# Moving the first output chunk of each later unit's weight mixing from the tensor engine to the vector engine, with new operand loads, eviction split and semaphore counts

A Trainium2 kernel in raw Bass, reviewed for correctness before it was run.

## The reference

~~~python
import numpy as np
import jax
import jax.numpy as jnp
def _softmax(x, axis=-1):
    return jax.nn.softmax(x, axis=axis)
def _gelu(x):
    return jax.nn.gelu(x, approximate=True)
def _silu(x):
    return jax.nn.silu(x)
def _sigmoid(x):
    return jax.nn.sigmoid(x)
def _layernorm(x, axis=-1, eps=1e-05):
    m = jnp.mean(x, axis=axis, keepdims=True)
    v = jnp.var(x, axis=axis, keepdims=True)
    return (x - m) / jnp.sqrt(v + eps)
def _scatter_add(tgt, idx, src, axis=0):
    return tgt.at[idx].add(src)
def _segment_sum(src, seg, n):
    return jax.ops.segment_sum(src, seg, n)
kernel_name = 'mk_cond_resid_d1_seqx_r2_b8e4bc'
def setup_inputs(seed: int=0):
    np.random.seed(seed)
    _w = jnp.asarray
    def _rec_inputs():
        import jax
        import jax.numpy as jnp
        _rk = jax.random.key(seed)
        x = 7.22e-05 + 1 * jax.random.normal(jax.random.fold_in(_rk, 1), (128, 128, 512), jnp.float32)
        _lenS = 128 - jax.random.randint(jax.random.fold_in(_rk, 7), (128,), 0, max(1, 128 // 4) + 1, jnp.int32)
        _lenS2 = 128 - jax.random.randint(jax.random.fold_in(_rk, 8), (128,), 0, max(1, 128 // 4) + 1, jnp.int32)
        cond_8 = jax.random.uniform(jax.random.fold_in(_rk, 11), (128, 8), jnp.float32, 0.0, 0.999837)
        return (x, cond_8)
    x, cond_8 = _rec_inputs()
    def _L0_cond_setup():
        import jax, jax.numpy as jnp
        import numpy as np
        key = jax.random.key(seed)
        k1, k2, k3, k4, k5 = jax.random.split(key, 5)
        B, N, T, O, G = (32, 128, 512, 512, 8)
        x = jax.random.normal(k1, (B, N, T), dtype=jnp.float32)
        y = jax.random.uniform(k2, (B, G), dtype=jnp.float32)
        weight = jax.random.normal(k3, (G, O, T), dtype=jnp.float32) * (1.0 / np.sqrt(T))
        mask = jax.random.uniform(k4, (O, T), dtype=jnp.float32)
        bias = jax.random.normal(k5, (O,), dtype=jnp.float32)
        return {'x': x, 'y': y, 'weight': weight, 'mask': mask, 'bias': bias}
    _L0_cond_all = _L0_cond_setup()
    _L0_cond_in = {k: v for k, v in _L0_cond_all.items() if k in ('weight', 'mask', 'bias')}
    del _L0_cond_all
    return {'x': x, 'cond_8': cond_8, 'L0_cond_weight': _L0_cond_in['weight'], 'L0_cond_mask': _L0_cond_in['mask'], 'L0_cond_bias': _L0_cond_in['bias']}
def reference(x, cond_8, L0_cond_weight, L0_cond_mask, L0_cond_bias):
    import jax
    import jax.numpy as jnp
    def _L0_cond_ref(x, y, weight, mask, bias):
        import jax, jax.numpy as jnp
        import numpy as np
        masked_w = weight * mask[None, :, :]
        w_bot = jnp.einsum('bg,got->bot', y, masked_w)
        return jnp.einsum('bnt,bot->bno', x, w_bot) + bias
    x = x + _L0_cond_ref(x, cond_8, L0_cond_weight, L0_cond_mask, L0_cond_bias)
    return x
_drawn_inputs = setup_inputs
def setup_inputs(seed=0):
    import zlib
    import numpy as np
    out = dict(_drawn_inputs(seed))
    spreads = {}
    factors = {}
    for name, (base, spread) in spreads.items():
        noise = np.random.default_rng([zlib.crc32(name.encode()), seed]).standard_normal(out[name].shape)
        drawn = base * np.exp(spread * noise) if base else spread * noise
        out[name] = jnp.asarray(drawn.astype(out[name].dtype))
    for name, factor in factors.items():
        out[name] = (out[name] * factor).astype(out[name].dtype)
    return out
~~~

## The kernel before

This version passed the check below.

~~~python
import concourse.bass as bass
from concourse import mybir
from contextlib import ExitStack
P = 128
NB, NN, NT, NO, NG = 128, 128, 512, 512, 8
W = 32
SL = 256
SLICES = NO // SL
WINDOWS = NB // W
KT = NT // P
UNITS = WINDOWS * SLICES
GB = 2
GROUPS = W // GB
STEPS = UNITS * GROUPS
CO = 16
CS = SL // CO
BURSTS = UNITS * CS
TR = 32
TO = TR // NG
TILES = P // TR
BANK = 512
BANKS = 8
assert CS == GROUPS
XRING = 10
MASKN = 2
OUTB = 6
WARM = 2
HALF = CS // 2
EARLY = GROUPS // 2
SOON = 3
PIECES = [(0, _g, 0, HALF) for _g in range(EARLY)] + [(0, _g, HALF, CS) for _g in range(EARLY)]
PIECES += [(0, _g, 0, CS) for _g in range(EARLY, GROUPS)]
for _u in range(1, UNITS):
    PIECES += [(_u, 0, 0, HALF), (_u, 0, HALF, CS)] + [(_u, _g, 0, CS) for _g in range(1, GROUPS)]
LAST = len(PIECES) - 1
ENDING = ((0, 0, SL), (1, 0, SL // 2), (1, SL // 2, SL))
DONE_WITH = {(_u, _g): _m for _m, (_u, _g, _, _) in enumerate(PIECES)}
def bursts_before(m):
    if m < EARLY:
        return {2: (8, 9), 4: (10, 11), 6: (12, 13), 7: (14, 15)}.get(m, ())
    u, g, c, _ = PIECES[m]
    n = u * GROUPS + g
    pairs = n and n % 2 == 0 and (u == 0 or c == 0) and n + CS - 1 < BURSTS
    return (n + CS - 2, n + CS - 1) if pairs else ()
AHEAD = {1, 3, 5, 7, 8, 10, 12, 14}
OWN_X = 2 * EARLY + GROUPS - EARLY
X_LEAD = 4
TAKEN = [(_b, _j) for _b in range(HALF) for _j in range(TILES)]
for _m in range(LAST + 1):
    TAKEN += [(_b, _j) for _b in bursts_before(_m) for _j in range(TILES)] + [(_m, None)]
TAKEN += [(LAST + _i, None) for _i in range(1, len(ENDING))]
BANK_OF = {_key: _i for _i, _key in enumerate(TAKEN)}
def on_vector(b, j):
    return j == 3 or j == 1 and b not in BY_VECTOR[:2]
def parts_of(b):
    if b == HALF - 2:
        return tuple((b, j, 0, SOON if j else GROUPS) for j in range(TILES))
    if b == HALF - 1:
        return (tuple((b, j, 0, SOON) for j in range(TILES)) +
                tuple((b - 1, j, SOON, GROUPS) for j in range(1, TILES)) +
                tuple((b, j, SOON, GROUPS) for j in range(TILES)))
    if b % CS < CS - 1:
        return tuple((b, j, 0, GROUPS) for j in range(TILES))
    return tuple((b, j, at, end) for at, end in ((0, SOON), (SOON, GROUPS)) for j in range(TILES))
BY_VECTOR = (0, 1, 3)
BY_POOL = tuple(_c for _c in range(CS) if _c not in BY_VECTOR)
DONE, _count = {}, [0, 0]
for _b in range(BURSTS):
    for _a, _j, _, _g in parts_of(_b):
        _count[on_vector(_a, _j)] += 1
        DONE[_a, _j, _g] = _count[on_vector(_a, _j)]
LAST_UNIT = (WINDOWS - 1) * GROUPS
LOAD_W_AT = {LAST_UNIT - GROUPS + 14 + _c // 2 * 3: _c for _c in range(0, CS, 2)}
def cond_resid_kernel(nc: bass.Bass, x, xn, w, mask, bias, yblk, eye, out):
    fp32 = mybir.dt.float32
    bf16 = mybir.dt.bfloat16
    ALU = mybir.AluOpType
    ACT = mybir.ActivationFunctionType
    ctx = ExitStack()
    with ctx:
        def sb(name, shape, dt):
            return ctx.enter_context(nc.sbuf_tensor(name, shape, dt))
        def sem(name):
            return ctx.enter_context(nc.semaphore(name))
        wbot = sb("wbot", [P, CS * GROUPS * KT * GB * CO], fp32)
        sums = wbot[:, :].rearrange("p (i q k h o) -> p i q k h o", i=CS, q=GROUPS, k=KT, h=GB)
        wm = sb("wm", [P, CS, NT], fp32)
        xs = sb("xs", [P, XRING, GB, KT, NN], fp32)
        staged = sb("staged", [P, OUTB, BANK], fp32)
        mask_sb = sb("mask_sb", [P, MASKN, NT], fp32)
        bias_sb = sb("bias_sb", [P, NO], fp32)
        y_sb = sb("y_sb", [P, WINDOWS, W * TO], fp32)
        eye_sb = sb("eye_sb", [P, P // CO + 1, P], bf16)
        ones_sb = eye_sb[:, P // CO, :]
        first_mask = xs[:, 2:2 + CS // 2, :, :, :].rearrange("p a b k n -> p (a b) (k n)")
        ps = [ctx.enter_context(nc.psum_tensor(f"ps{i}", [P, BANK], fp32)) for i in range(BANKS)]
        s_zeros = sem("s_zeros")
        s_y = sem("s_y")
        s_y_rest = sem("s_y_rest")
        s_blank = sem("s_blank")
        s_eye = sem("s_eye")
        s_bias = sem("s_bias")
        s_w = [sem(f"s_w{i}") for i in range(CS)]
        s_mask = [sem(f"s_mask{i}") for i in range(CS)]
        s_mul_v = sem("s_mul_v")
        s_mul_p = sem("s_mul_p")
        s_x = [sem(f"s_x{i}") for i in range(XRING)]
        s_xn = [sem(f"s_xn{i}") for i in range(OUTB)]
        s_xb = sem("s_xb")
        s_s1 = sem("s_s1")
        s_ev_v = sem("s_ev_v")
        s_ev_a = sem("s_ev_a")
        s_s2 = sem("s_s2")
        s_o = sem("s_o")
        s_out = [sem(f"s_out{i}") for i in range(OUTB)]
        block = ctx.enter_context(nc.Block())
        def tile_ready(eng, b, j):
            eng.wait_ge(s_s1, b * TILES + j + 1)
            if b >= CS:
                u, c = divmod(b, CS)
                eng.wait_ge(s_s2, DONE_WITH[u - 1, c] + 1)
        def tile_place(b, j, first, end):
            u, c = divmod(b, CS)
            o = slice(j * TO, (j + 1) * TO)
            if u % 2:
                return sums[:, first:end, c, :, :, o].rearrange("p g k h o -> p (k h) g o")
            return sums[:, c, first:end, :, :, o].rearrange("p g k h o -> p (k h) g o")
        def tile_sums(b, j, first, end):
            return ps[BANK_OF[b, j] % BANKS][:, :].rearrange("p (a g o) -> p a g o", g=GROUPS, o=TO)[:, :, first:end, :]
        def tile_evicted(eng, b, j, end):
            eng.wait_ge(s_ev_v if on_vector(b, j) else s_ev_a, DONE[b, j, end])
        def masked(eng, s, c):
            if s == 0 and c in BY_VECTOR:
                eng.wait_ge(s_mul_v, BY_VECTOR.index(c) + 1)
            else:
                eng.wait_ge(s_mul_p, len(BY_POOL) + c + 1 if s else BY_POOL.index(c) + 1)
        def multiply_mask(eng, s, c):
            lead = LEAD[c] if s == 0 else c - c % 2
            eng.wait_ge(s_w[lead], 16 * (s + 1))
            eng.wait_ge(s_mask[lead], 16 * (s + 1))
            by = first_mask[:, c, :] if s == 0 else mask_sb[:, c % MASKN, :]
            return eng.tensor_tensor(wm[:, c, :], wm[:, c, :], by, ALU.mult)
        def rows_of(array, m):
            u, g, c, end = PIECES[m]
            return array[u * GROUPS + g, :, c * CO * GB:end * CO * GB]
        def staged_of(m):
            u, g, c, end = PIECES[m]
            return staged[:, m % OUTB, 0:(end - c) * CO * GB]
        def stored(eng, m):
            eng.wait_ge(s_out[m % OUTB], 16 * (m // OUTB + 1))
        @block.sync
        def _(eng):
            def load_w(s, c, count):
                if s:
                    eng.wait_ge(s_s1, ((WINDOWS * s - 1) * CS + c + count) * TILES)
                eng.dma_start(wm[:, c:c + count, :], w[s, :, c:c + count, :]).then_inc(s_w[c], 16)
                if s:
                    if c >= MASKN:
                        masked(eng, s, c - 1)
                    eng.dma_start(mask_sb[:, 0:count, :], mask[s, :, c:c + count, :]).then_inc(s_mask[c], 16)
                elif c:
                    eng.dma_start(first_mask[:, c:c + count, :], mask[s, :, c:c + count, :]).then_inc(s_mask[c], 16)
            def load_x(n):
                if n >= XRING:
                    eng.wait_ge(s_s2, DONE_WITH[divmod(n - XRING, GROUPS)] + 1)
                elif n >= 2:
                    masked(eng, 0, n * 2 - 4)
                    masked(eng, 0, n * 2 - 3)
                u, g = divmod(n, GROUPS)
                eng.dma_start(xs[:, n % XRING, :, :, :], x[u % WINDOWS * GROUPS + g]).then_inc(s_x[n % XRING], 16)
            def load_xn(m):
                stored(eng, m - OUTB)
                eng.dma_start(staged_of(m), rows_of(xn, m)).then_inc(s_xn[m % OUTB], 16)
            for c in range(HALF):
                load_w(0, c, 1)
            load_x(0)
            load_x(1)
            load_w(0, 8, 2)
            load_x(2)
            load_x(3)
            load_w(0, 10, 2)
            load_x(4)
            load_x(5)
            load_w(0, 12, 2)
            load_x(6)
            load_w(0, 14, 2)
            for n in range(7, XRING):
                load_x(n)
            ahead = OWN_X
            for n in range(XRING, STEPS):
                end = DONE_WITH[divmod(n - XRING, GROUPS)] + X_LEAD + 1
                for m in range(ahead, end):
                    load_xn(m)
                ahead = max(ahead, end)
                load_x(n)
                if n in LOAD_W_AT:
                    load_w(1, LOAD_W_AT[n], 2)
            for m in range(ahead, LAST + 1):
                load_xn(m)
        @block.scalar
        def _(eng):
            def evict(behind):
                for b, j, first, end in parts_of(behind):
                    if not on_vector(b, j):
                        tile_ready(eng, b, j)
                        eng.activation(tile_place(b, j, first, end), tile_sums(b, j, first, end),
                                       ACT.Copy).then_inc(s_ev_a, 1)
            def store_out(m):
                eng.wait_ge(s_o, m + 1)
                eng.dma_start(rows_of(out, m), staged_of(m)).then_inc(s_out[m % OUTB], 16)
            def store_last():
                for i, (h, o, end) in enumerate(ENDING):
                    eng.wait_ge(s_o, LAST + i + 1)
                    eng.dma_start(out[STEPS - 1, :, h * SL + o:h * SL + end],
                                  staged[:, LAST % OUTB, h * SL + o:h * SL + end]).then_inc(s_out[LAST % OUTB], 16)
            eng.dma_start(first_mask[:, 0, :], mask[0, :, 0, :]).then_inc(s_mask[0], 16)
            eng.dma_start(y_sb[:, 0, :], yblk[0]).then_inc(s_y, 16)
            eng.wait_ge(s_blank, 1)
            for j in range(TILES):
                eng.dma_start(eye_sb[j * TR:j * TR + TO, :, :].rearrange("p v t -> p (v t)").bitcast(fp32),
                              eye[j]).then_inc(s_eye, 16)
            for b in range(HALF):
                evict(b)
                if b == HALF - 3:
                    eng.dma_start(bias_sb[:, :], bass.AP(tensor=bias.tensor, offset=bias.offset,
                                                         ap=[[0, P], [1, NO]])).then_inc(s_bias, 16)
            kept = 0
            for m in range(LAST + 1):
                if m == 5:
                    eng.dma_start(y_sb[:, 1:WINDOWS, :],
                                  yblk[1:WINDOWS].rearrange("w p c -> p w c")).then_inc(s_y_rest, 16)
                for i, b in enumerate(bursts_before(m)):
                    evict(b)
                    if i == 0:
                        for t in range(kept, m):
                            store_out(t)
                        kept = m
                if m - kept >= 2:
                    for t in range(kept, m):
                        store_out(t)
                    kept = m
            for t in range(kept, LAST):
                store_out(t)
            store_last()
            for i in range(OUTB):
                count = len(range(i, LAST + 1, OUTB)) + (len(ENDING) - 1 if i == LAST % OUTB else 0)
                eng.wait_ge(s_out[i], 16 * count)
        @block.gpsimd
        def _(eng):
            eng.memset(eye_sb[:, :, :].rearrange("p v t -> p (v t)").bitcast(fp32), 0.0).then_inc(s_blank, 1)
            for s in range(SLICES):
                for c in range(CS) if s else BY_POOL:
                    multiply_mask(eng, s, c).then_inc(s_mul_p, 1)
        @block.vector
        def _(eng):
            def evict(behind):
                for b, j, first, end in parts_of(behind):
                    if on_vector(b, j):
                        tile_ready(eng, b, j)
                        eng.tensor_copy(tile_place(b, j, first, end), tile_sums(b, j, first, end)).then_inc(s_ev_v, 1)
            def bias_of(m):
                u, g, c, end = PIECES[m]
                o = u // WINDOWS * SL + c * CO
                width = (end - c) * CO
                return bias_sb[:, o:o + width].unsqueeze(1).to_broadcast([P, GB, width])
            def by_batch(at):
                return at.rearrange("p (b o) -> p b o", b=GB)
            def add_bias_to_x(m):
                slot = m % OUTB
                eng.wait_ge(s_xn[slot], 16 * len(range(m, OWN_X - 1, -OUTB)))
                eng.tensor_tensor(by_batch(staged_of(m)), by_batch(staged_of(m)), bias_of(m), ALU.add).then_inc(s_xb, 1)
            def add_sums(m):
                if m == 0:
                    eng.wait_ge(s_bias, 16)
                if m >= OWN_X:
                    eng.wait_ge(s_xb, m - OWN_X + 1)
                elif m >= OUTB:
                    stored(eng, m - OUTB)
                if m < LAST:
                    eng.wait_ge(s_s2, m + 1)
                    at = by_batch(staged_of(m))
                    total = ps[BANK_OF[m, None] % BANKS][:, 0:staged_of(m).shape[1]]
                    eng.tensor_tensor(at, by_batch(total), at if m >= OWN_X else bias_of(m), ALU.add).then_inc(s_o, 1)
                    return
                for i, (h, o, end) in enumerate(ENDING):
                    at = staged_of(m)[:, h * SL + o:h * SL + end]
                    eng.wait_ge(s_s2, m + i + 1)
                    eng.tensor_tensor(at, ps[BANK_OF[m + i, None] % BANKS][:, 0:end - o], at, ALU.add).then_inc(s_o, 1)
            eng.memset(staged[:, 0, :], 0.0).then_inc(s_zeros, 1)
            multiply_mask(eng, 0, 0).then_inc(s_mul_v, 1)
            for b in range(HALF):
                if b + 1 in BY_VECTOR:
                    multiply_mask(eng, 0, b + 1).then_inc(s_mul_v, 1)
                evict(b)
            for m in range(LAST + 1):
                for b in bursts_before(m):
                    evict(b)
                add_sums(m)
                if OWN_X <= m + 1 <= LAST:
                    add_bias_to_x(m + 1)
        @block.tensor
        def _(eng):
            def room(key):
                i = BANK_OF[key]
                if i >= BANKS:
                    b, j = TAKEN[i - BANKS]
                    if j is None:
                        eng.wait_ge(s_o, b + 1)
                    else:
                        tile_evicted(eng, b, j, GROUPS)
                return ps[i % BANKS]
            def burst(b):
                u, c = divmod(b, CS)
                s, win = divmod(u, WINDOWS)
                own = s * SL // P + c * CO // P
                rows = [slice(j * TR, (j + 1) * TR) for j in range(TILES)]
                bank = [ps[BANK_OF[b, j] % BANKS] for j in range(TILES)]
                ahead, behind = b in AHEAD, u == 0 and b not in AHEAD
                others = [k for k in range(KT) if k != own]
                def add_x():
                    if b == 0:
                        eng.wait_ge(s_eye, 16 * TILES)
                    for j in range(TILES):
                        if ahead:
                            room((b, j))
                        ins = eng.matmul(bank[j][:, own * P:(own + 1) * P], eye_sb[rows[j], c % (P // CO), :],
                                         ones_sb[rows[j], :], start=ahead, stop=behind)
                        if behind:
                            ins.then_inc(s_s1, 1)
                if b == 0:
                    eng.wait_ge(s_y, 16)
                if b == CS:
                    eng.wait_ge(s_y_rest, 16)
                if win == 0:
                    masked(eng, s, c)
                if ahead:
                    add_x()
                for k in [own] + others if ahead else others + [own]:
                    for j in range(TILES):
                        if not ahead and k == others[0]:
                            room((b, j))
                        ins = eng.matmul(bank[j][:, k * P:(k + 1) * P], wm[rows[j], c, k * P:(k + 1) * P],
                                         y_sb[rows[j], win, :], start=not (ahead and k == own),
                                         stop=not (behind and k == own))
                        if not behind and k == (others[-1] if ahead else own):
                            ins.then_inc(s_s1, 1)
                if behind:
                    add_x()
            def group_ready(u, g, end):
                n = u * GROUPS + g
                eng.wait_ge(s_x[n % XRING], 16 * (n // XRING + 1))
                if g in (0, SOON):
                    b = u * CS + end - 1
                    soon = g == 0 and len(parts_of(b)) > TILES
                    for j in range(TILES):
                        tile_evicted(eng, b, j, SOON if soon else GROUPS)
                return xs[:, n % XRING, :, :, :]
            def piece(m):
                u, g, c, end = PIECES[m]
                width = (end - c) * CO
                group = group_ready(u, g, end)
                bank = room((m, None))
                for h in range(GB):
                    for k in range(KT):
                        at = sums[:, g, c:end, k, h, :] if u % 2 else sums[:, c:end, g, k, h, :]
                        ins = eng.matmul(bank[:, h * width:(h + 1) * width], group[:, h, k, :], at,
                                         start=(k == 0), stop=(k == KT - 1))
                ins.then_inc(s_s2, 1)
            def last_piece():
                u, g, _, _ = PIECES[LAST]
                group = group_ready(u, g, CS)
                for i, (h, o, end) in enumerate(ENDING):
                    bank = room((LAST + i, None))
                    for k in range(KT):
                        ins = eng.matmul(bank[:, 0:end - o], group[:, h, k, :], sums[:, g, o // CO:end // CO, k, h, :],
                                         start=(k == 0), stop=(k == KT - 1))
                    ins.then_inc(s_s2, 1)
            eng.wait_ge(s_zeros, 1)
            for _ in range(WARM):
                eng.matmul(ps[BANKS - 1][:, :], staged[:, 0, 0:P], staged[:, 0, :], start=True, stop=True)
            for b in range(HALF):
                burst(b)
            for m in range(LAST):
                for b in bursts_before(m):
                    burst(b)
                piece(m)
            last_piece()
LEAD = {_c: _c if _c < HALF else _c - _c % 2 for _c in range(CS)}
def kernel(x, cond_8, L0_cond_weight, L0_cond_mask, L0_cond_bias):
    import numpy as np
    import concourse.bacc as bacc
    from concourse.bass_utils import run_bass_kernel_spmd
    fp32 = mybir.dt.float32
    nc = bacc.Bacc("TRN2", target_bir_lowering=False, num_devices=1, dynamic_dma_scratch_size=64)
    y = np.asarray(cond_8).T
    a = {
        "x": np.asarray(x).reshape(NB // GB, GB, NN, KT, P).transpose(0, 4, 1, 3, 2),
        "xn": np.asarray(x).reshape(NB // GB, GB, NN, SLICES, SL).transpose(3, 0, 2, 1, 4).reshape(STEPS, NN, GB * SL),
        "w": np.asarray(L0_cond_weight).reshape(NG, SLICES, CS, CO, NT).transpose(1, 3, 0, 2, 4)
        .reshape(SLICES, P, CS, NT),
        "mask": np.broadcast_to(np.asarray(L0_cond_mask).reshape(SLICES, CS, CO, 1, NT).transpose(0, 2, 3, 1, 4),
                                (SLICES, CO, NG, CS, NT)).reshape(SLICES, P, CS, NT),
        "bias": np.asarray(L0_cond_bias),
    }
    a["xn"][GROUPS::GROUPS] = (a["xn"][GROUPS::GROUPS].reshape(UNITS - 1, NN, GB, 2, SL // 2)
                               .transpose(0, 1, 3, 2, 4).reshape(UNITS - 1, NN, GB * SL))
    blocks = np.zeros((WINDOWS, CO, NG, GB, GROUPS, TO), y.dtype)
    for o in range(CO):
        blocks[:, o, :, :, :, o % TO] = y.reshape(NG, WINDOWS, GROUPS, GB).transpose(1, 0, 3, 2)
    a["yblk"] = blocks.reshape(WINDOWS, P, W * TO)
    eye = np.zeros((TILES, TO, P // CO + 1, P), np.uint16)
    for j in range(TILES):
        for o in range(TO):
            eye[j, o, P // CO, o::TO] = 0x3F80
            for v in range(P // CO):
                eye[j, o, v, v * CO + j * TO + o] = 0x3F80
    a["eye"] = eye.reshape(TILES, TO, (P // CO + 1) * P).view(np.float32)
    arrays, aps = {}, {}
    for name, v in a.items():
        arrays[f"in_{name}"] = v = np.ascontiguousarray(v)
        aps[name] = nc.dram_tensor(f"in_{name}", v.shape, mybir.dt.from_np(v.dtype), kind="ExternalInput").ap()
    out = nc.dram_tensor("out", (STEPS, NN, GB * SL), fp32, kind="ExternalOutput").ap()
    cond_resid_kernel(nc, aps["x"], aps["xn"], aps["w"], aps["mask"], aps["bias"], aps["yblk"], aps["eye"], out)
    r = run_bass_kernel_spmd(nc, [arrays], core_ids=[0])
    got = np.array(r.results[0]["out"])
    got[GROUPS::GROUPS] = (got[GROUPS::GROUPS].reshape(UNITS - 1, NN, 2, GB, SL // 2)
                           .transpose(0, 1, 3, 2, 4).reshape(UNITS - 1, NN, GB * SL))
    got = got.reshape(SLICES, NB // GB, NN, GB, SL)
    full = np.ascontiguousarray(got.transpose(1, 3, 2, 0, 4)).reshape(NB, NN, NO)
    first = got[0, :EARLY].reshape(EARLY, NN, 2, GB, SL // 2).transpose(0, 3, 1, 2, 4)
    full[:EARLY * GB, :, :SL] = first.reshape(EARLY * GB, NN, SL)
    return full
~~~

## The change

The tensor engine is to be relieved of one burst in sixteen. For units 1 to 7, chunk 0 of the mixed weights is no longer made by matmuls. The vector engine accumulates it straight into `sums` with one `tensor_scalar` and seven `scalar_tensor_tensor` ops per batch, spread over the pieces by `side_ops`. Transposed weights reuse `wm[:, 0, :]` and the spent `eye_sb`, while the coefficients arrive in double-buffered half windows in `y_all`. PSUM evictions from unit 1 on go mostly to the scalar engine, and burst counts are renumbered through `NTH`.

~~~diff
--- before.py
+++ after.py
@@ -18,8 +18,20 @@
 TR = 32
 TO = TR // NG
 TILES = P // TR
 BANK = 512
+SIDE = 2 * GB
+STEP_OPS = SIDE * NG
+UNIT_OPS = GROUPS // 2 * STEP_OPS
+def by_tensor(b):
+    return b < CS or b % CS != 0
+def side_ops(m):
+    u, g, c, _ = PIECES[m]
+    if g < 2:
+        return 0 if u == 0 or (g == 0 and c == 0) else STEP_OPS // 4 if g == 0 else STEP_OPS - STEP_OPS // 4
+    if u == UNITS - 1 or (u == 0 and m < EARLY) or g == GROUPS - 1:
+        return 0
+    return 28 if g % 2 else 8
 BANKS = 8
 assert CS == GROUPS
 XRING = 10
 MASKN = 2
@@ -40,18 +52,21 @@
         return {2: (8, 9), 4: (10, 11), 6: (12, 13), 7: (14, 15)}.get(m, ())
     u, g, c, _ = PIECES[m]
     n = u * GROUPS + g
     pairs = n and n % 2 == 0 and (u == 0 or c == 0) and n + CS - 1 < BURSTS
-    return (n + CS - 2, n + CS - 1) if pairs else ()
+    return tuple(b for b in (n + CS - 2, n + CS - 1) if by_tensor(b)) if pairs else ()
 AHEAD = {1, 3, 5, 7, 8, 10, 12, 14}
 OWN_X = 2 * EARLY + GROUPS - EARLY
 X_LEAD = 4
 TAKEN = [(_b, _j) for _b in range(HALF) for _j in range(TILES)]
 for _m in range(LAST + 1):
     TAKEN += [(_b, _j) for _b in bursts_before(_m) for _j in range(TILES)] + [(_m, None)]
 TAKEN += [(LAST + _i, None) for _i in range(1, len(ENDING))]
 BANK_OF = {_key: _i for _i, _key in enumerate(TAKEN)}
+NTH = {_b: _i for _i, _b in enumerate(_b for _b in range(BURSTS) if by_tensor(_b))}
 def on_vector(b, j):
+    if b >= CS:
+        return j == 3 and b % CS >= CS - 2
     return j == 3 or j == 1 and b not in BY_VECTOR[:2]
 def parts_of(b):
     if b == HALF - 2:
         return tuple((b, j, 0, SOON if j else GROUPS) for j in range(TILES))
@@ -64,15 +79,15 @@
     return tuple((b, j, at, end) for at, end in ((0, SOON), (SOON, GROUPS)) for j in range(TILES))
 BY_VECTOR = (0, 1, 3)
 BY_POOL = tuple(_c for _c in range(CS) if _c not in BY_VECTOR)
 DONE, _count = {}, [0, 0]
-for _b in range(BURSTS):
+for _b in NTH:
     for _a, _j, _, _g in parts_of(_b):
         _count[on_vector(_a, _j)] += 1
         DONE[_a, _j, _g] = _count[on_vector(_a, _j)]
 LAST_UNIT = (WINDOWS - 1) * GROUPS
 LOAD_W_AT = {LAST_UNIT - GROUPS + 14 + _c // 2 * 3: _c for _c in range(0, CS, 2)}
-def cond_resid_kernel(nc: bass.Bass, x, xn, w, mask, bias, yblk, eye, out):
+def cond_resid_kernel(nc: bass.Bass, x, xn, w, mask, bias, yblk, eye, wt, mt, yall, out):
     fp32 = mybir.dt.float32
     bf16 = mybir.dt.bfloat16
     ALU = mybir.AluOpType
     ACT = mybir.ActivationFunctionType
@@ -91,8 +106,11 @@
         bias_sb = sb("bias_sb", [P, NO], fp32)
         y_sb = sb("y_sb", [P, WINDOWS, W * TO], fp32)
         eye_sb = sb("eye_sb", [P, P // CO + 1, P], bf16)
         ones_sb = eye_sb[:, P // CO, :]
+        y_all = sb("y_all", [P, 2, W // 2 * NG], fp32)
+        mask_t = sb("mask_t", [P, SLICES, KT * CO], fp32)
+        w_t = [wm[:, 0, :], eye_sb[:, :, :].rearrange("p v t -> p (v t)").bitcast(fp32)[:, 0:NT]]
         first_mask = xs[:, 2:2 + CS // 2, :, :, :].rearrange("p a b k n -> p (a b) (k n)")
         ps = [ctx.enter_context(nc.psum_tensor(f"ps{i}", [P, BANK], fp32)) for i in range(BANKS)]
         s_zeros = sem("s_zeros")
         s_y = sem("s_y")
@@ -103,8 +121,13 @@
         s_w = [sem(f"s_w{i}") for i in range(CS)]
         s_mask = [sem(f"s_mask{i}") for i in range(CS)]
         s_mul_v = sem("s_mul_v")
         s_mul_p = sem("s_mul_p")
+        s_y_all = [sem(f"s_y_all{i}") for i in range(2)]
+        s_w_t = [sem(f"s_w_t{i}") for i in range(SLICES)]
+        s_mask_t = sem("s_mask_t")
+        s_mul_t = sem("s_mul_t")
+        s_side = sem("s_side")
         s_x = [sem(f"s_x{i}") for i in range(XRING)]
         s_xn = [sem(f"s_xn{i}") for i in range(OUTB)]
         s_xb = sem("s_xb")
         s_s1 = sem("s_s1")
@@ -114,9 +137,9 @@
         s_o = sem("s_o")
         s_out = [sem(f"s_out{i}") for i in range(OUTB)]
         block = ctx.enter_context(nc.Block())
         def tile_ready(eng, b, j):
-            eng.wait_ge(s_s1, b * TILES + j + 1)
+            eng.wait_ge(s_s1, NTH[b] * TILES + j + 1)
             if b >= CS:
                 u, c = divmod(b, CS)
                 eng.wait_ge(s_s2, DONE_WITH[u - 1, c] + 1)
         def tile_place(b, j, first, end):
@@ -132,9 +155,9 @@
         def masked(eng, s, c):
             if s == 0 and c in BY_VECTOR:
                 eng.wait_ge(s_mul_v, BY_VECTOR.index(c) + 1)
             else:
-                eng.wait_ge(s_mul_p, len(BY_POOL) + c + 1 if s else BY_POOL.index(c) + 1)
+                eng.wait_ge(s_mul_p, len(BY_POOL) + c if s else BY_POOL.index(c) + 1)
         def multiply_mask(eng, s, c):
             lead = LEAD[c] if s == 0 else c - c % 2
             eng.wait_ge(s_w[lead], 16 * (s + 1))
             eng.wait_ge(s_mask[lead], 16 * (s + 1))
@@ -150,15 +173,16 @@
             eng.wait_ge(s_out[m % OUTB], 16 * (m // OUTB + 1))
         @block.sync
         def _(eng):
             def load_w(s, c, count):
+                end, at = c + count, 1 if s and c == 0 else c
                 if s:
-                    eng.wait_ge(s_s1, ((WINDOWS * s - 1) * CS + c + count) * TILES)
-                eng.dma_start(wm[:, c:c + count, :], w[s, :, c:c + count, :]).then_inc(s_w[c], 16)
+                    eng.wait_ge(s_s1, (NTH[(WINDOWS * s - 1) * CS + end - 1] + 1) * TILES)
+                eng.dma_start(wm[:, at:end, :], w[s, :, at:end, :]).then_inc(s_w[c], 16)
                 if s:
                     if c >= MASKN:
                         masked(eng, s, c - 1)
-                    eng.dma_start(mask_sb[:, 0:count, :], mask[s, :, c:c + count, :]).then_inc(s_mask[c], 16)
+                    eng.dma_start(mask_sb[:, at - c:count, :], mask[s, :, at:end, :]).then_inc(s_mask[c], 16)
                 elif c:
                     eng.dma_start(first_mask[:, c:c + count, :], mask[s, :, c:c + count, :]).then_inc(s_mask[c], 16)
             def load_x(n):
                 if n >= XRING:
@@ -207,8 +231,17 @@
                                        ACT.Copy).then_inc(s_ev_a, 1)
             def store_out(m):
                 eng.wait_ge(s_o, m + 1)
                 eng.dma_start(rows_of(out, m), staged_of(m)).then_inc(s_out[m % OUTB], 16)
+            def load_y(half):
+                win, at = divmod(half + 2, 2)
+                win %= WINDOWS
+                if half >= 2:
+                    eng.wait_ge(s_side, (half - 1) * UNIT_OPS // 2)
+                count = W // 2 * NG
+                eng.dma_start(y_all[:, half % 2, :],
+                              bass.AP(tensor=yall.tensor, offset=yall.offset + (win * 2 + at) * count,
+                                      ap=[[0, P], [1, count]])).then_inc(s_y_all[half % 2], 16)
             def store_last():
                 for i, (h, o, end) in enumerate(ENDING):
                     eng.wait_ge(s_o, LAST + i + 1)
                     eng.dma_start(out[STEPS - 1, :, h * SL + o:h * SL + end],
@@ -223,16 +256,28 @@
                 evict(b)
                 if b == HALF - 3:
                     eng.dma_start(bias_sb[:, :], bass.AP(tensor=bias.tensor, offset=bias.offset,
                                                          ap=[[0, P], [1, NO]])).then_inc(s_bias, 16)
-            kept = 0
+            kept = asked = 0
             for m in range(LAST + 1):
                 if m == 5:
                     eng.dma_start(y_sb[:, 1:WINDOWS, :],
                                   yblk[1:WINDOWS].rearrange("w p c -> p w c")).then_inc(s_y_rest, 16)
-                for i, b in enumerate(bursts_before(m)):
+                if m == 8:
+                    eng.wait_ge(s_s1, TILES)
+                    eng.dma_start(w_t[0], wt[0]).then_inc(s_w_t[0], 16)
+                    eng.dma_start(mask_t[:, :, :], mt.rearrange("s p c -> p s c")).then_inc(s_mask_t, 16)
+                while asked < 2 * (UNITS - 1) and (asked < 2 and m >= 8 or asked >= 2 and (asked - 1) * UNIT_OPS // 2 <= sum(
+                        side_ops(t) for t in range(m - 1))):
+                    load_y(asked)
+                    asked += 1
+                if m == OWN_X:
+                    eng.wait_ge(s_s1, CS * TILES)
+                    eng.dma_start(w_t[1], wt[1]).then_inc(s_w_t[1], 16)
+                behind = bursts_before(m)
+                for i, b in enumerate(behind):
                     evict(b)
-                    if i == 0:
+                    if i == (len(behind) - 1 if b >= CS and behind[0] % CS == CS - 2 else 0):
                         for t in range(kept, m):
                             store_out(t)
                         kept = m
                 if m - kept >= 2:
@@ -248,9 +293,9 @@
         @block.gpsimd
         def _(eng):
             eng.memset(eye_sb[:, :, :].rearrange("p v t -> p (v t)").bitcast(fp32), 0.0).then_inc(s_blank, 1)
             for s in range(SLICES):
-                for c in range(CS) if s else BY_POOL:
+                for c in range(1, CS) if s else BY_POOL:
                     multiply_mask(eng, s, c).then_inc(s_mul_p, 1)
         @block.vector
         def _(eng):
             def evict(behind):
@@ -285,20 +330,55 @@
                 for i, (h, o, end) in enumerate(ENDING):
                     at = staged_of(m)[:, h * SL + o:h * SL + end]
                     eng.wait_ge(s_s2, m + i + 1)
                     eng.tensor_tensor(at, ps[BANK_OF[m + i, None] % BANKS][:, 0:end - o], at, ALU.add).then_inc(s_o, 1)
+            def multiply_mask_t(s):
+                if s == 0:
+                    eng.wait_ge(s_mask_t, 16)
+                eng.wait_ge(s_w_t[s], 16)
+                sets = w_t[s].rearrange("p (g c) -> p g c", g=NG)
+                eng.tensor_tensor(sets, sets, mask_t[:, s, :].unsqueeze(1).to_broadcast([P, NG, KT * CO]),
+                                  ALU.mult).then_inc(s_mul_t, 1)
+            def make_side(q):
+                u, at = divmod(q, UNIT_OPS)
+                u += 1
+                step, at = divmod(at, STEP_OPS)
+                i, a = divmod(at, SIDE)
+                g, h = step * 2 + a // GB, a % GB
+                s, win = divmod(u, WINDOWS)
+                if q % UNIT_OPS == 0:
+                    eng.wait_ge(s_s2, DONE_WITH[u - 1, 0] + 1)
+                    if u == 1 or win == 0:
+                        multiply_mask_t(s)
+                    eng.wait_ge(s_mul_t, s + 1)
+                to = sums[:, g, 0, :, h, :] if u % 2 else sums[:, 0, g, :, h, :]
+                by = w_t[s].rearrange("p (g k o) -> p g k o", g=NG, k=KT)[:, i, :, :]
+                if q % (UNIT_OPS // 2) == 0:
+                    half = q // (UNIT_OPS // 2)
+                    eng.wait_ge(s_y_all[half % 2], 16 * (half // 2 + 1))
+                half, b = divmod((g * GB + h) * NG + i, W // 2 * NG)
+                y_own = y_all[:, half, b:b + 1]
+                if i == 0:
+                    eng.tensor_scalar(to, by, y_own, None, ALU.mult).then_inc(s_side, 1)
+                else:
+                    eng.wait_ge(s_side, q - SIDE + 1)
+                    eng.scalar_tensor_tensor(to, by, y_own, to, ALU.mult, ALU.add).then_inc(s_side, 1)
             eng.memset(staged[:, 0, :], 0.0).then_inc(s_zeros, 1)
             multiply_mask(eng, 0, 0).then_inc(s_mul_v, 1)
             for b in range(HALF):
                 if b + 1 in BY_VECTOR:
                     multiply_mask(eng, 0, b + 1).then_inc(s_mul_v, 1)
                 evict(b)
+            made = 0
             for m in range(LAST + 1):
                 for b in bursts_before(m):
                     evict(b)
                 add_sums(m)
                 if OWN_X <= m + 1 <= LAST:
                     add_bias_to_x(m + 1)
+                for q in range(made, made + side_ops(m)):
+                    make_side(q)
+                made += side_ops(m)
         @block.tensor
         def _(eng):
             def room(key):
                 i = BANK_OF[key]
@@ -353,8 +433,10 @@
                     b = u * CS + end - 1
                     soon = g == 0 and len(parts_of(b)) > TILES
                     for j in range(TILES):
                         tile_evicted(eng, b, j, SOON if soon else GROUPS)
+                if u and g % 2 == 0:
+                    eng.wait_ge(s_side, (u - 1) * UNIT_OPS + (g // 2 + 1) * STEP_OPS)
                 return xs[:, n % XRING, :, :, :]
             def piece(m):
                 u, g, c, end = PIECES[m]
                 width = (end - c) * CO
@@ -401,8 +483,13 @@
         "mask": np.broadcast_to(np.asarray(L0_cond_mask).reshape(SLICES, CS, CO, 1, NT).transpose(0, 2, 3, 1, 4),
                                 (SLICES, CO, NG, CS, NT)).reshape(SLICES, P, CS, NT),
         "bias": np.asarray(L0_cond_bias),
     }
+    a["wt"] = (np.asarray(L0_cond_weight).reshape(NG, SLICES, CS, CO, KT, P)[:, :, 0].transpose(1, 4, 0, 3, 2)
+               .reshape(SLICES, P, NG * KT * CO))
+    a["mt"] = (np.asarray(L0_cond_mask).reshape(SLICES, CS, CO, KT, P)[:, 0].transpose(0, 3, 2, 1)
+               .reshape(SLICES, P, KT * CO))
+    a["yall"] = np.asarray(cond_8).reshape(NB * NG)
     a["xn"][GROUPS::GROUPS] = (a["xn"][GROUPS::GROUPS].reshape(UNITS - 1, NN, GB, 2, SL // 2)
                                .transpose(0, 1, 3, 2, 4).reshape(UNITS - 1, NN, GB * SL))
     blocks = np.zeros((WINDOWS, CO, NG, GB, GROUPS, TO), y.dtype)
     for o in range(CO):
@@ -419,9 +506,10 @@
     for name, v in a.items():
         arrays[f"in_{name}"] = v = np.ascontiguousarray(v)
         aps[name] = nc.dram_tensor(f"in_{name}", v.shape, mybir.dt.from_np(v.dtype), kind="ExternalInput").ap()
     out = nc.dram_tensor("out", (STEPS, NN, GB * SL), fp32, kind="ExternalOutput").ap()
-    cond_resid_kernel(nc, aps["x"], aps["xn"], aps["w"], aps["mask"], aps["bias"], aps["yblk"], aps["eye"], out)
+    cond_resid_kernel(nc, aps["x"], aps["xn"], aps["w"], aps["mask"], aps["bias"], aps["yblk"], aps["eye"], aps["wt"], aps["mt"],
+                      aps["yall"], out)
     r = run_bass_kernel_spmd(nc, [arrays], core_ids=[0])
     got = np.array(r.results[0]["out"])
     got[GROUPS::GROUPS] = (got[GROUPS::GROUPS].reshape(UNITS - 1, NN, 2, GB, SL // 2)
                            .transpose(0, 1, 3, 2, 4).reshape(UNITS - 1, NN, GB * SL))
~~~

## The check

The check is the build for the chip, then a run in the instruction-level simulator with its race detector on. The run must end, and the outputs must be finite and agree with the reference within bounds. The ways it can end:

A. it passes
B. a data race: two accesses to the same memory (SBUF, PSUM or DRAM) that nothing orders, a PSUM bank conflict among them
C. a semaphore race: a wait that different increments can meet, or an increment or clear that is not ordered with a wait and can change what the wait sees
D. deadlock or hang: instructions wait on each other for ever, whether the build finds the cycle, the simulator stops, or the run times out
E. NaN or inf turns up in an output or on the way
F. wrong values: finite, but they differ from the reference by more than the check allows
G. a read of memory that was never written or still holds another tile's data, or an access out of bounds
H. the build refuses the kernel: no space, an operand or instruction that the hardware rules do not allow, or a check of the builder such as low-precision accumulation
I. the chip stops the program with an error

## The review, before the run

**Side-op counts.** Each unit needs 256 ops. Groups 2 to 14 of the unit before give 7·8 + 6·28 = 224, and the unit's own group 0 second half and group 1 give 8 + 24. PE waits for `(u - 1) * UNIT_OPS + (g // 2 + 1) * STEP_OPS`. Steps 0 to 6 are made one unit earlier, and step 7 is made after group 1 but needed at group 14. This is consistent.

**`sums` chunk 0.** The vector engine writes only after `s_s2 >= DONE_WITH[u - 1, 0] + 1`. PE reads after `s_side`. The in-place accumulate waits `q - SIDE + 1`, which is the previous op on the same batch. Safe.

**`w_t[0]` over `wm[:, 0, :]`.** The load waits `s_s1 >= TILES`, so burst 0 has finished. The slice-1 load starts at `at = 1` and pool starts at chunk 1, so nothing overwrites it. Safe.

**`w_t[1]` over `eye_sb`.** The load waits for 64 on `s_s1`, after the last `add_x`. The view has 576 fp32 columns and 512 are used. Safe.

**`y_all`.** Half h is reloaded after `s_side >= (h - 1) * 128`, when its previous readers are done. The vector engine waits `16 * (half // 2 + 1)`. Scalar requests halves 0 and 1 at m = 8 and each later half about 100 ops before it is needed, so no cycle arises.

**Renumbering.** `tile_ready`, `load_w`, `DONE`, `BANK_OF` and `masked` (13 + c for slice 1) follow the shortened burst list. `group_ready` names only chunks 7 and 15, which still exist. `on_vector` is used alike by evictors and waiters.

**Layouts.** `wt` is (slice, p, g, k, o) and `mt` is (slice, p, k, o). The index `(g * GB + h) * NG + i` matches `cond_8` flattened. All of it stays fp32.

**Space.** The tensors take 229,120 of 229,376 bytes per partition, plus the small DMA scratch. This is tight but appears to fit.

**`y_sb`, the least trusted place.** PE still reads `y_sb[rows[j], win, :]` for the fifteen remaining bursts of each unit. Window 0 is guarded by `s_y` at `b == 0`. Windows 1 to 3 come from scalar's DMA at `m == 5`, which increments `s_y_rest`.

The only wait on that semaphore is in `burst`: `if b == CS: eng.wait_ge(s_y_rest, 16)`. `CS` is 16, and `by_tensor(16)` is false because `16 % 16 == 0`. At m = 10, `bursts_before` now returns only `(17,)`. `burst(16)` is never called, so the wait is never emitted.

Burst 17 has `win = 1` and reads the bytes that DMA writes. Other semaphores do not close the gap:
- Its `room` waits cover evictions of tiles (14,3) and (15,0..2). These show at most that scalar has issued the DMA.
- Issue is not completion. The Trainium skill's DMA page says that completion is not FIFO per issuing engine and that only the full semaphore count means the data has landed.
- No other instruction waits on `s_y_rest`, so no transitive path through that semaphore exists either.

The DMA probably lands before piece 10 in simulated time, so the values could well be right. The write and the read are still unordered, and that is what a race detector reports. The guard had to move to the first tensor burst of unit 1, which is `CS + 1`.

Chances: A 5%, B 87%, C 1%, D 2%, E 0.5%, F 1%, G 1.5%, H 2%, I 0%.

Forecast: B

## The result

The version failed with a data race.

~~~text
RaceCondition: Single-core race (core 0)
READ(y_sb) without proper synchronization with prior op WRITE(y_sb) that updates s_y_rest to 16, but this READ only waited on s_y_rest >= 0. The prior op is SDMA packets on HWDGE queue of Activation (qActDynamicHW) engines 0,1,2,3,4,5,6,7,8,9,10,11,12,13,14,15 (#11 on engine 0).
Prior Instruction I-682 : ACT DMACopy out=[dt.float32@y_sb_set+128:[[512, 128], [128, 3], [1, 128]]] in=[dt.float32@in_yblk_set+16384:[[128, 128], [16384, 3], [1, 128]]] queue=qActDynamicHW mode=Copy oob_is_err=True cce_op=AluOpType.bypass single_packet=False ant_dge_precooked=True  update:S[s_y_rest]+=16
Current Instruction I-7108 :  PE Matmult wait:S[s_ev_v]>=32 out=[dt.float32@ps2_set+128:[[512, 128], [1, 128]]] in=[dt.float32@y_sb_set+128:[[512, 32], [1, 128]], dt.float32@wm_set+640:[[8192, 32], [1, 128]]] start_tensor_calc=True stop_tensor_calc=True tile_size=(32, 128) tile_position=(0, 0) 
~~~

## The repair

A later version passed the same check. Against the failing version:

~~~diff
--- before.py
+++ after.py
@@ -409,7 +409,7 @@
                             ins.then_inc(s_s1, 1)
                 if b == 0:
                     eng.wait_ge(s_y, 16)
-                if b == CS:
+                if b == CS + 1:
                     eng.wait_ge(s_y_rest, 16)
                 if win == 0:
                     masked(eng, s, c)
~~~

## Why

The fault is a guard whose only carrier was removed from the program. `y_sb` windows 1 to 3 are filled by one DMA that the scalar engine issues at `m == 5`, with `.then_inc(s_y_rest, 16)`. The only wait on that semaphore is inside `burst(b)`, in the lines `if b == CS:` and `eng.wait_ge(s_y_rest, 16)`. That test was sound while every burst number was run on the tensor engine.

The change adds `return b < CS or b % CS != 0` in `by_tensor` and filters `bursts_before` with it. For b = 16 the expression is false, because 16 is not below `CS` and 16 % 16 is 0. `PIECES[10]` is unit 0, group 2, second half, so n = 2. `bursts_before(10)` used to give (16, 17) and now gives (17,). `burst(16)` is never called, so the wait is never built. `CS` itself did not change.

The tool's operands name the trip.
- The read is `y_sb_set+128` with 128 columns. A window holds `W * TO` = 128 words, so this is window 1.
- The other operand is `wm_set+640`, which is 512 + 128: chunk 1, k = 1.
- Chunk 1 of window 1 is burst 17. Its `own` is 0, so its first matmul takes k = 1 with j = 0, and the row range of 32 at tile position (0, 0) agrees.

The wait shown on that matmul also agrees. `TAKEN` puts (17, 0) at index 74, which is bank 2, and `ps2_set+128` is the output. Index 66 is (14, 3), whose eviction is vector increment 32, hence `wait:S[s_ev_v]>=32`.

The prior write is `y_sb_set+128:[[512, 128], [128, 3], [1, 128]]`, which is windows 1 to 3, with `update:S[s_y_rest]+=16`. Nothing on the tensor engine ever waits on that semaphore, so the detector reports that the read "only waited on s_y_rest >= 0".

The eviction waits do not help. They can show that the scalar engine got past issuing the DMA, but not that the DMA finished.

The repair is one line: `if b == CS:` becomes `if b == CS + 1:`. Burst 17 is the first tensor burst with `win` above 0, so the wait again stands ahead of the first read of windows 1 to 3. Later bursts of those windows follow in the tensor engine's program order. The wait asks for the full 16 increments of the one DMA that raises `s_y_rest`. This cures the ordering and does not merely quiet the report. It cannot block for ever, because the scalar engine issues that DMA at `m == 5`, before any work that depends on burst 17.

No other line differs between the failing and the passing version. The `y_all`, `w_t`, `s_side`, `NTH` and eviction changes therefore have nothing to do with the failure.

The run does not settle whether the values in the failing version would have been right. It stopped at the race.

## On a chip

The missing order is real on a chip: the matmul would read old bytes of `y_sb` if the DMA had not landed, giving wrong mixed weights with no error required. The Trainium skill's DMA page says only the full semaphore count means the data has landed. The DMA is issued several pieces before the read, so it may usually win in practice, but no chip run is shown.

## The review in hindsight

The review was right in both letter and place. The deciding step was to ask where the one wait on `s_y_rest` sits and then to evaluate `by_tensor(16)`: "`burst(16)` is never called, so the wait is never emitted". It went on to check the first burst that does run, 17, and found `win = 1` there. It also tested the waits that might have covered the read by accident. It named the `room` waits on (14,3) and (15,0..2) and observed that they bear on issue, not on completion.

The tool confirmed this closely. The reported read is window 1 and chunk 1, and the wait it carries, `S[s_ev_v]>=32`, is the eviction of (14,3). The review also named the place for the guard, `CS + 1`, which is what the repair does.

The parts it called safe are borne out as far as the check goes, since the repaired version passed with those lines unchanged. No flaw that bears on the outcome is to be named.

## What to carry to other kernels

When a change drops some trips of a loop, list every wait and every other one-time action keyed on a trip number, and check that this trip still runs. A wait hung on `b == CS` disappears silently when trip `CS` is filtered out, although neither the wait nor its semaphore was edited. Then check for each one-time load that its semaphore is still waited on before the first remaining reader, because another engine's later progress may show no more than that the DMA was issued.
